# A change to a kernel

A Trainium2 kernel in raw Bass. Each change is traced through the code before it is run; then its result is given, and at the end why.

## The inputs

From the reference program:

~~~python
kernel_name = 'mk_flamingo_gated_d1_seqx_r4_ca9f71'
~~~

The reference program's inputs, by name, type and shape:

~~~text
x: float32 [4, 512, 256]
ctx_512: float32 [4, 1601, 128]
g_xattn: float32 [1]
g_ffn: float32 [1]
L0_xattn_Wk: float32 [256, 256]
L0_xattn_bk: float32 [256]
L0_xattn_Wq: float32 [256, 256]
L0_xattn_bq: float32 [256]
L0_xattn_Wv: float32 [256, 256]
L0_xattn_bv: float32 [256]
L0_xattn_Wck: float32 [128, 256]
L0_xattn_bck: float32 [256]
L0_xattn_Wcq: float32 [256, 256]
L0_xattn_bcq: float32 [256]
L0_xattn_Wcv: float32 [128, 256]
L0_xattn_bcv: float32 [256]
L0_xattn_Wp: float32 [256, 256]
L0_xattn_bp: float32 [256]
L0_ffn_sg: float32 [704, 256]
L0_ffn_su: float32 [704, 256]
L0_ffn_sd: float32 [256, 704]
L0_ffn_rg: float32 [7, 704, 256]
L0_ffn_ru: float32 [7, 704, 256]
L0_ffn_rd: float32 [7, 256, 704]
L0_ffn_wr: float32 [7, 256]
L0_ffn_rb: float32 [7]
~~~

## The kernel

This version passes the check below. Parts that the changes do not touch are left out, as marked.

~~~python
from contextlib import ExitStack
import numpy as np
import concourse.bass as bass
from concourse import mybir
F32 = mybir.dt.float32
BF16 = mybir.dt.bfloat16
U32 = mybir.dt.uint32
ACT = mybir.ActivationFunctionType
ALU = mybir.AluOpType
AX_X = mybir.AxisListType.X
P = 128
B, T, C = 4, 512, 256
TC, CC = 1601, 128
H, D = 16, 16
NB = 4
NS = NB + 2
NU = B * H
TT = T // P
NT = B * TT
# ... lines 20 to 22 left out
NE, I = 7, 704
# ... lines 24 to 27 left out
IT = len(CUTS)
# ... lines 29 to 38 left out
SCALE = float(D) ** -0.5
EPS = 1e-5
LOW = -1e30
KROWS = 6 * D
MROWS = 2
VW = 32
# ... lines 45 to 54 left out
BUF_AT = [0, 1024, 2048, 3072, 4096, 5120]
BUF_END = 6144
NG = len(GROUPS)
PHASES = [[(X, 0), (X, 1), (X, 2), (Y, 0)], [(X, 3), (X, 4), (X, 5), (Y, 1)],
          [(X, 6), (X, 7), (X, 8), (X, 12)], [(X, 9), (X, 10), (X, 11), (Y, 2), (Y, 3)]]
NPH = len(PHASES)
EXPS_BY = [2, 4, 6, NG]
MASKS_BY = [1, 2, 2, TT]
MASKED = [(0, 1), (1, 3), (2, 7), (3, 7)]
WHERE = {(c, kt): BUF_AT[BUFFER[g]] + c0 for g, grp in enumerate(GROUPS) for c, kt, c0 in grp}
NR = 4
VR = 2
NQ = 5
CROSS, SELF, REST_SUMS = (0, 1, 2), 3, 4
CPAD = CT * P
KSIZE, QSIZE = (T + CPAD) // 2, T
BACK = 4
DONE = NMAX - BACK
MAXED = NMAX + DONE
LN_SUMS_AT, LN_STD_AT, LN_ROWS_AT = [15, 20, 20, 20], [10, 15, 15, 15], [8, 11, 11, 11]
# ... lines 75 to 83 stand in the diff
            out.append(("values", 3))
        if g == 3:
            out += [("spare",), ("values", 0)]
        if g == 5:
            out.append(("values", 1))
        if g == 7:
            out += [("rest",), ("values", 2)]
    return out
PE_ORDER = schedule()
ENTRIES = [item for item in PE_ORDER if item[0] in ("max", "spare", "rest")]
RING = 3
assert len(ENTRIES) % RING == 0
XN_BANK = [0, 1, 4, 5, 6, 4, 5, 6]
GH = P // D
NGRP = NU // GH
BEGUN = GH - 2
TURNS = NGRP - 1
DENS_IN, RECIP_IN, SUMS_IN, OUT_IN, RECIP_AT = 3, 4, 6, 7, 6
assert GH % NR == 0 and BEGUN >= 2
def group_of(u):
    done = u - BEGUN
    return divmod(done, GH) if 0 <= done < GH * TURNS else (None, None)
def run_steps(step):
    for u in range(NU):
        step(u, u % NR, u > 0, u + 1 < NU, u + 2 < NU, *group_of(u))
FIRST_AHEAD = 16
AHEAD = 10
TURN_AHEAD = 4
# ... lines 112 to 114 left out
def program(nc, a):
    ctx = ExitStack()
    with ctx:
        def sb(name, shape, dt=F32):
            return ctx.enter_context(nc.sbuf_tensor(name, shape, dt))
        def sem(name):
            return ctx.enter_context(nc.semaphore(name))
        q_parts = nc.dram_tensor("q_parts", (NU, D, 3, 2 * T), BF16, kind="Internal").ap()
        k_parts = nc.dram_tensor("k_parts", (NU, D, 3, T + TC), BF16, kind="Internal").ap()
        o_parts = nc.dram_tensor("o_parts", (NU, NQ * VW, T), F32, kind="Internal").ap()
        recip_rows = nc.dram_tensor("recip_rows", (NGRP, 2, GH, T), F32, kind="Internal").ap()
        xn_rows = nc.dram_tensor("xn_rows", (NTOK, C), F32, kind="Internal").ap()
        ps = ctx.enter_context(nc.psum_tensor("ps", [P, 7, 512], F32))
        ps7 = ctx.enter_context(nc.psum_tensor("ps7", [P, 512], F32))
# ... lines 129 to 131 left out
        shared = sb("shared", [P, NT * C])
        xn = shared[:, :].rearrange("p (t c) -> p t c", t=NT)
        parts = [("values", NU * VT * D), ("big", B * TC), ("kst", (NR - 1) * KSIZE), ("qst", (NR - 1) * QSIZE),
                 ("vst", VR * VT * VW), ("wq", 6 * C), ("wck", C), ("wv", 2 * C), ("wcv", C), ("res", NB * 512)]
# ... lines 136 to 142 left out
        v_all = region("values").rearrange("p (u t d) -> p u t d", u=NU, t=VT)
# ... lines 144 to 161 left out
        st = sb("st", [P, NT, 6])
        mv = sb("mv", [P, NT, 2])
        sd = sb("sd", [P, NT])
        rs = sb("rs", [P, NT])
        work = sb("work", [P, 3 * 1024])
        cut = work[:, :].bitcast(BF16).rearrange("p (b i t) -> p b i t", b=NB, i=3)
        res = region("res").rearrange("p (b t) -> p b t", b=NB)
        assert KSIZE + QSIZE <= 6 * T
        kst = [region("kst")[:, r * KSIZE:(r + 1) * KSIZE] for r in range(NR - 1)]
        qst = [region("qst")[:, r * QSIZE:(r + 1) * QSIZE] for r in range(NR - 1)]
        kst.append(shared[:, 0:KSIZE])
        qst.append(shared[:, KSIZE:KSIZE + QSIZE])
        kst = [k.bitcast(BF16) for k in kst]
        qst = [q.bitcast(BF16).rearrange("p (i t) -> p i t", i=2) for q in qst]
        vst = region("vst").rearrange("p (r t w) -> p r t w", r=VR, t=VT)
        pr = big[:, 0:BUF_END]
        mx = sb("mx", [P, TT, NCH + 1])
        mneg = sb("mneg", [P, 2, TT])
        mcols = sb("mcols", [P, P], BF16)
        mparts = mcols[:, 0:MROWS * 2 * TT].rearrange("p (m i t) -> p m i t", m=MROWS, i=2)
# ... lines 182 to 188 stand in the diff
        cross_num = [shared[:, 6 * T:7 * T], shared[:, 7 * T:8 * T], region("wq")[:, 0:T]]
        wr_cols = sb("wr_cols", [P, 2, VW])
        router = sb("router", [P, 4 * NT * E8])
        lg, key, s1, s2 = [router[:, NT * E8 * i:NT * E8 * (i + 1)].rearrange("p (t e) -> p t e", t=NT)
                        for i in range(4)]
        logit_rows = wp[:, :, :].rearrange("p k c -> p (k c)")
        took = key
        m1 = sb("m1", [P, NT])
        m2 = sb("m2", [P, NT])
        km = sb("km", [P, NT])
        e2 = sb("e2", [P, NT])
        rd = sb("rd", [P, NT])
        weight = sb("weight", [P, TOP, NT])
        tile_expert = sb("tile_expert", [P, NSLOT], U32)
        slot_table = sb("slot_table", [P, NSLOT, 2], U32)
        slot_weight = router[:, 0:NSLOT]
        rt_end = [(NE - 1) * WE]
        def rt(*shape):
            n = int(np.prod(shape))
            o = rt_end[0]
# ... lines 209 to 217 left out
        before, ones, slot_of, bounds, below, tile_no, tile_begin, token_no, spare_row = [
            rconst[:, c0:c1] for c0, c1 in ROUTE_AT]
# ... lines 220 to 233 left out
        passed = lanes[:, 0:E8 * NT].rearrange("p (e t) -> p e t", e=E8)
        reached = lanes[:, E8 * NT:E8 * NT + NSLOT * (NE - 1)].rearrange("p (i e) -> p i e", i=NSLOT)
        LEAD = NT // 2
        running = lanes[:, 4 * P:4 * P + 2 * (LEAD + NT) * E8].rearrange("p (b t e) -> p b t e", b=2, t=LEAD + NT)
        table = rt(NSLOT)
        empty = rt(NSLOT)
        result_at = rt(NSLOT)
        back = rt(NSLOT)
        weights = arena[:, 0:(NE + 1) * WE].rearrange("p (e w) -> p e w", e=NE + 1)
        wgus = weights[:, SHARED, 0:4 * I].rearrange("p (k i) -> p k i", k=2)
        wds = weights[:, SHARED, 4 * I:WE].rearrange("p (i c) -> p i c", i=IT)
        hT = [work[:, :].rearrange("p (i t) -> p i t", i=IT),
              shared[:, 0:IT * T].rearrange("p (i t) -> p i t", i=IT)]
        HT_TILES = IT * T // C
        xg = wp
        yt = bv
        xgT = work[:, 0:4 * P].rearrange("p (b k t) -> p b k t", b=2, k=2)
        gate_s = work[:, 4 * P:4 * P + I].rearrange("p (c i) -> p c i", c=2)
        hid = work[:, 4 * P + I:4 * P + 2 * I].rearrange("p (c i) -> p c i", c=2)
        hidT = work[:, 4 * P + 2 * I:4 * P + 2 * I + IT * P].rearrange("p (i t) -> p i t", i=IT)
        names = ("loaded first_load early late masks_load x_first seq1 seq2 seq3 setup_done ln_done std_ready sqrt_done prep_mm prep_freed hi_done mid_done "
                 "split_done scr0 scr1 scr2 scr3 scr4 scr5 stack0 stack1 stack2 stack3 v_ready qk_done exp_done pv_done max_mm max_red mcols_clear "
                 "m_all m_hi m_split rows_tr rows_evac rows_ready masked o_evac o_written rest_evac rest_written parts_free den_in num_in den_half den_sum den_third num_half num_third num_sum recip_done recip_out recip_in y_cross y_self y_done dve_chain "
                 "pool_chain proj_mm xn_turned xn_freed x2_ready tanh_done bias_gated x_biased wr_ready logits_mm logits_out logits_turned gap_ready exp2_done "
                 "first_rows rows_out took_ready counts_mm counts_out lane_ready table_mm table_out "
                 "shared_load routed_load route_load up_mm silu_done h_done down_mm acc_done gathered0 gathered1 turned xT_ready "
                 "up2_mm silu2_done h2_done h_turned hT_ready down2_mm y_ready scattered based routed").split()
        S = {n: sem(n) for n in names}
        scr = [S[f"scr{i}"] for i in range(NS)]
        stack = [S[f"stack{i}"] for i in range(NR)]
        sequence = [S["x_first"], S["seq1"], S["seq2"], S["seq3"]]
        gathered = [S["gathered0"], S["gathered1"]]
        block = ctx.enter_context(nc.Block())
        def bank_of(*item):
            return (ps[:, 4, :], ps[:, 5, :], ps7[:, :])[ENTRIES.index(item) % RING]
        rows_bank = ps[:, 6, 0:P]
        def sequences(b0, b1):
            return (x[:, b0 * TT:b1 * TT, :], a["x"][b0 * T:b1 * T].rearrange("(t p) c -> p t c", p=P))
        first_cols = PREP_CHUNKS[0][1]
        first_loads = [
            (wck, a["Wck"]), (wcv, a["Wcv"]), (ctxT[:, 0:first_cols], a["ctxT"][:, 0:first_cols]), (bqk[:, :, :], a["bqk"]),
        ]
        early_loads = [
            (bv[:, :, :], a["bvp"]), (ctxT[:, first_cols:TC], a["ctxT"][:, first_cols:TC]),
        ]
        weight_loads = [
            (ident[:, :], a["ident"]),
            (wq[:, 0], a["Wq"].rearrange("(k p) c -> p k c", p=P)),
            (wq[:, 1], a["Wcq"].rearrange("(k p) c -> p k c", p=P)),
            (wq[:, 2], a["Wk"].rearrange("(k p) c -> p k c", p=P)),
            (wv, a["Wv"].rearrange("(k p) c -> p k c", p=P)),
        ]
        mask_loads = [(masks, a["masks"]), (gates[:, :], a["gates"])]
        late_loads = [
            (wp[:, :, :], a["Wp"].rearrange("(k p) c -> p k c", p=P)),
# ... lines 289 to 291 left out
        for b in range(1, B):
            later_loads.append((*sequences(b, b + 1), sequence[b]))
            for c0, c1 in ((b * TC, b * TC + TC // 2), (b * TC + TC // 2, (b + 1) * TC)):
                later_loads.append((ctxT[:, c0:c1], a["ctxT"][:, c0:c1], sequence[b]))
# ... lines 296 to 309 left out
        for b in range(B):
            rest = contexts[b][FIRST_AHEAD + TURN_AHEAD if b == 0 else AHEAD:] + (contexts[b + 1][:AHEAD] if b < B - 1 else [])
            section = mixed(rest, own[b])
            if b < B - 1:
                section = section[:-TURN_AHEAD] + turns[b + 1] + section[-TURN_AHEAD:]
            sections.append(section)
# ... lines 316 to 321 left out
        NSPLIT = len(split_of)
        SWITCH = min(s for n, s in split_of.items() if n >= len(sections[0]) + len(sections[1]))
        LOAD_AFTER = [*range(5), *range(6, 6 + 2 * (len(later_loads) - 8), 2)]
        LOAD_AFTER += [max(SWITCH, LOAD_AFTER[-1]) + 6 + 2 * i for i in range(3)]
        def cut_slot(s):
            if s % NS < NB:
                return cut[:, s % NS, :, :]
            at = (0 if s >= SWITCH else B - 1) * TC + (s % NS - NB) * (3 * T // 2)
            return ctxT[:, at:at + 3 * T // 2].bitcast(BF16).rearrange("p (i t) -> p i t", i=3)
        def res_slot(s):
            if s % NS < NB:
                return res[:, s % NS, :]
            b = 0 if s >= SWITCH else B - 1
            return xnT[:, b, s % NS - NB, :]
        def uses(k, before):
            return len(range(k, before, NS))
# ... lines 338 to 346 left out
        for n in split_of:
            if len(BIAS_AT) < NT and n > max(SETUP + 12, turn_at[len(BIAS_AT) // TT]):
                BIAS_AT.append(n)
# ... lines 350 to 357 left out
        def _(sp):
            for dst, src in first_loads:
                sp.dma_start(dst, src).then_inc(S["first_load"], 16)
            for dst, src in early_loads:
                sp.dma_start(dst, src).then_inc(S["early"], 16)
            dst, src = sequences(0, 1)
            sp.dma_start(dst, src).then_inc(S["x_first"], 16)
            for dst, src in weight_loads:
                sp.dma_start(dst, src).then_inc(S["loaded"], 16)
            RUNS = ((0, 48), (48, 80), (80, 96))
            def stack_load(u, r, run, q):
                d0, d1 = RUNS[run]
                n = (d1 - d0) // D
                if q:
                    dst = qst[r][d0:d1, :, :].rearrange("p i t -> p (i t)")
                    src = q_parts[bass.ds(u, 1), :, 0:n, :]
                else:
                    dst = kst[r][d0:d1, 0:T + TC]
                    src = k_parts[bass.ds(u, 1), :, 3 - n:3, :]
                sp.dma_start(dst, src.rearrange("a d i t -> (a i) d t")).then_inc(stack[r], 16)
# ... lines 378 to 381 left out
            first_stacks = [(r, r, run, q) for r in range(NR - 1) for run in range(3) for q in (True, False)]
            for n, p in enumerate(pieces):
# ... lines 384 to 387 left out
                i = s - (FIRST + NB)
                if i == 0:
                    for k in range(NS):
                        sp.wait_ge(scr[k], 16 * uses(k, FIRST))
                    sp.wait_ge(S["pool_chain"], 3 * NR)
                    sp.wait_ge(S["setup_done"], 1)
                if 0 <= i < len(first_stacks):
                    stack_load(*first_stacks[i])
                sp.wait_ge(S["split_done"], s + 1)
                sp.dma_start(scratch(b, t, hf, c0, c1), cut_slot(s)[:, :, 0:c1 - c0]).then_inc(scr[s % NS], 16)
                if s == LOAD_AFTER[-3]:
                    for k in range(NB, NS):
                        sp.wait_ge(scr[k], 16 * uses(k, SWITCH))
                if s in LOAD_AFTER:
                    dst, src, landed = later_loads[LOAD_AFTER.index(s)]
                    sp.dma_start(dst, src).then_inc(landed, 16)
            sp.wait_ge(S["pool_chain"], 3 * NR + 1)
            stack_loads(NR - 1, NR - 1)
            for k in range(NS):
                sp.wait_ge(scr[k], 16 * uses(k, NSPLIT))
            def sums_store(v):
                sp.wait_ge(S["o_evac"], v + 1)
# ... lines 410 to 416 stand in the diff
                sp.wait_ge(S["rest_written"], j * (16 * GH) + 16 * h1)
                heads = o_parts[bass.ds(j * GH + h0, h1 - h0)]
                for q in range(NQ):
                    src = heads[:, VW * q + D:VW * q + D + 1, :].rearrange("u a (d t) -> (u a) d t", t=DW)
                    sp.dma_start(den[h0 * D:h1 * D, q, :], src).then_inc(S["den_in"], 16)
            def num_load(j, q, h0=0, h1=GH):
                dst = [yT[:, j, :], *cross_num[0:2], self_num, cross_num[2]][q]
                sp.dma_start(dst[h0 * D:h1 * D, :], o_parts[bass.ds(j * GH + h0, h1 - h0)][:, VW * q:VW * q + D, :]
                             ).then_inc(S["num_in"], 16)
            def recip_store(j):
                sp.wait_ge(S["recip_done"], j + 1)
                for s in range(2):
                    sp.dma_start(recip_rows[bass.ds(j, 1), s, :, :].rearrange("a u (d t) -> (a u) d t", t=DW), recip[:, s, :]
                                 ).then_inc(S["recip_out"], 16)
            def recip_load(j):
                sp.wait_ge(S["recip_out"], j * 32 + 32)
                for s, dst in enumerate((cross_recip, self_recip)):
                    src = recip_rows[bass.ds(j, 1), s, :, :].rearrange("a u t -> (a u) t").unsqueeze(1)
                    sp.dma_start(dst, src.to_broadcast([GH, D, T])).then_inc(S["recip_in"], 16)
            def head(u, j, h, loads):
                sp.wait_ge(S["qk_done"], u * NG + NG)
                if loads:
                    stack_loads(u + NR, u % NR)
                if h == 2:
# ... lines 441 to 444 left out
                    num_load(j, 2)
                if h == 4:
                    num_load(j, SELF)
                    num_load(j, REST_SUMS)
                if h == 5:
                    recip_load(j)
                rest_store(u)
                sums_store(u)
                if h == 3:
                    recip_store(j)
            for u in range(NU - 2):
                head(u, *group_of(u), u + NR < NU)
                if u == NU - NR:
                    sp.dma_start(weights[:, SHARED, :], a["experts"][SHARED]).then_inc(S["shared_load"], 16)
            den_load(NGRP - 1, 0, GH - 2)
            for q in range(NQ):
                num_load(NGRP - 1, q, 0, GH - 2)
            rest_store(NU - 2)
            sums_store(NU - 2)
            den_load(NGRP - 1, GH - 2, GH - 1)
# ... lines 465 to 471 stand in the diff
            recip_store(NGRP - 1)
            recip_load(NGRP - 1)
            sp.wait_ge(S["pv_done"], NU * NPH)
            sp.dma_start(rconst, a["route"]).then_inc(S["route_load"], 16)
            for b in range(B):
                sp.wait_ge(S["ln_done"], NT + TT * (b + 1))
                sp.dma_start(xn_rows[b * T:(b + 1) * T].rearrange("(t p) c -> p t c", p=P),
                             xn[:, b * TT:(b + 1) * TT, :]).then_inc(S["first_rows" if b < B - 1 else "rows_out"], 16)
            sp.dma_start(a["out"][NTOK:NTOK + P], xn[:, NT - 1, :]).then_inc(S["rows_out"], 16)
            for e in range(NE - 1):
                sp.dma_start(weights[:, e, :], a["experts"][e]).then_inc(S["routed_load"], 16)
            sp.wait_ge(S["routed"], 1)
            sp.dma_start(weights[:, NE - 1, :], a["experts"][NE - 1]).then_inc(S["routed_load"], 16)
            for b in range(B):
                sp.wait_ge(S["acc_done"], b + 1)
                sp.dma_start(a["out"][b * T:(b + 1) * T].rearrange("(t p) c -> p t c", p=P),
                             x[:, b * TT:(b + 1) * TT, :]).then_inc(S["based"], 16)
            sp.wait_ge(S["based"], 16 * B)
            sp.wait_ge(S["scattered"], 16 * NSLOT)
        @block.tensor
        def _(pe):
# ... lines 493 to 520 left out
            def bank_free(u, *item):
# ... lines 522 to 525 left out
                if before[0] == "rest" and step >= 0:
                    pe.wait_ge(S["rest_evac"], step + 1)
                if before[0] == "max":
                    n = step * NMAX + (before[1] + 1)
                    if n > 0:
                        pe.wait_ge(S["max_red"], min(n, NU * NMAX - MAXED))
            def max_piece(u, r, c):
                bank_free(u, "max", c)
                v, piece, slot = (u + 1, c + DONE, r + 1) if c < BACK else (u + 2, c - BACK, r + 2)
                max_product(v, slot % NR, piece, bank_of("max", c)).then_inc(S["max_mm"], 1)
            def max_rows(v, out):
                pe.wait_ge(S["m_split"], v + 1)
                pe.matmul(out, mcols[:, :], identb[:, :],
                          start=True, stop=True).then_inc(S["rows_tr"], 1)
            pe.wait_ge(S["first_load"], FIRST_LOADS)
            for n, p in enumerate(pieces):
# ... lines 542 to 547 left out
                if n == ROWS_AT:
                    max_rows(0, ps7[:, 0:P])
                if b > 0 and n == begin[b]:
                    pe.wait_ge(sequence[b], 48)
                if p[0] == "max":
                    _, v, c = p
                    if v == 0 and c == 0:
                        pe.wait_ge(S["pool_chain"], 3 * NR)
# ... lines 556 to 574 left out
                else:
# ... lines 576 to 580 left out
                    else:
                        k0 = (t - TT) * P
                        kn = min(P, TC - k0)
                        mm = pe.matmul(bk[0:kn, 0:C], ctxT[:, b * TC + k0:b * TC + k0 + kn], wcv[:, :],
# ... lines 585 to 599 left out
            def values(u, r, phase):
                pe.wait_ge(S["exp_done"], u * NG + EXPS_BY[phase])
                pe.wait_ge(S["masked"], u * TT + MASKS_BY[phase])
                for cross, kt in PHASES[phase]:
                    c0 = WHERE[cross, kt]
                    if cross and kt == CT - 1:
                        mm = pe.matmul(bank_of("rest")[P - VW:P, :], vst[0:CTAIL, r % VR, TT + kt, :], pr[0:CTAIL, c0:c0 + T],
                                       start=True, stop=True, skip_group_check=True)
                    else:
                        first = 0 if cross else kt * P
                        q = kt % 3 if cross else SELF
                        mm = pe.matmul(ps[32 * q:32 * q + VW, 6, first:T], vst[:, r % VR, TT + kt if cross else kt, :],
# ... lines 612 to 614 left out
            def step(u, r, prev, nxt, nxt2, group=None, h=None):
                for item in PE_ORDER:
                    if item[0] == "score":
                        g = item[1]
                        if item[2] == 0:
                            if g == 0:
                                pe.wait_ge(S["rows_ready"], u * 16 + 16)
# ... lines 622 to 624 left out
                    elif item[0] == "values" and item[1] == NPH - 1:
                        if prev:
                            values(u - 1, (r - 1) % NR, NPH - 1)
                    elif item[0] == "values":
                        if item[1] == 2:
                            bank_free(u, "rest")
                        if item[1] == 0:
                            pe.wait_ge(S["v_ready"], u + 1)
                            if nxt:
                                pe.wait_ge(S["rows_evac"], u + 2)
                            elif prev:
                                pe.wait_ge(S["o_evac"], u)
                        values(u, r, item[1])
                    elif item[0] == "rows" and nxt:
                        if prev:
                            pe.wait_ge(S["o_evac"], u)
                        max_rows(u + 1, rows_bank)
                    elif item[0] == "max":
                        c = item[1]
                        if c < BACK and nxt:
                            max_piece(u, r, c)
                        elif c >= BACK and nxt2:
                            if c == BACK:
                                r2 = (r + 2) % NR
                                pe.wait_ge(stack[r2], (u + 2 - r2) * (96 // NR) + 96)
                            max_piece(u, r, c)
                if u == 1:
                    pe.wait_ge(S["pool_chain"], 3 * NR + 3)
            pe.wait_ge(S["prep_freed"], len(pieces))
            run_steps(step)
            values(NU - 1, (NU - 1) % NR, NPH - 1)
            def logits():
                pe.wait_ge(S["wr_ready"], 1)
                pe.wait_ge(S["xn_freed"], 2 * B)
                for k in range(2):
                    for b in range(B):
                        mm = pe.matmul(ps7[VW * b:VW * (b + 1), :], wr_cols[:, k, :], xnT[:, b, k, :],
                                       start=(k == 0), stop=(k == 1), skip_group_check=True)
                mm.then_inc(S["logits_mm"], 1)
            def turn_logits():
                pe.wait_ge(S["logits_out"], 1)
                for t in range(TT):
                    mm = pe.transpose(ps7[:, t * P:(t + 1) * P], logit_rows[:, t * P:(t + 1) * P], ident[:, :])
                mm.then_inc(S["logits_turned"], 1)
            pe.wait_ge(S["late"], LATE)
            pe.wait_ge(S["max_red"], NU * NMAX - MAXED)
            pe.wait_ge(S["rows_evac"], NU)
            def project(b):
                pe.wait_ge(S["y_done"], 2 * b + 2)
                for t in range(b * TT, (b + 1) * TT):
                    bk = ps[:, 4 + t % 3, 0:C]
                    if t == 2:
                        pe.wait_ge(S["o_evac"], NU)
# ... lines 678 to 690 left out
            def shared_up(tb, it0=0, it1=IT):
                for it in range(it0, it1):
                    k0 = tb * IT + it
                    if k0 >= 2:
                        pe.wait_ge(S["h_done"], k0 - 1)
                    elif k0 == 0:
                        pe.wait_ge(S["xn_freed"], 2)
                    for j, w0 in enumerate((it * P, I + REST + it * P) if it < WHOLE else (it * P,)):
                        for k in range(2):
                            mm = pe.matmul(ps[:, 2 * (k0 % 2) + j, :], wgus[:, k, w0:w0 + P],
# ... lines 701 to 719 left out
            def fill_table(c):
                for n in range(4 * c, 4 * c + 4):
                    pe.wait_ge(S["lane_ready"], n + 1)
                    for j in range(4):
                        mm = pe.matmul(ps7[:, 0:2 * NSLOT], in_lane[:, n % 2, j, :], row_in[:, 4 * (n % 4) + j, :],
# ... lines 725 to 752 left out
            def turn_hidden(i):
                for c in range(2):
                    pe.wait_ge(S["h2_done"], i * 2 + (c + 1))
                    bank = ps[:, 6, :] if c == 0 else ps7
# ... lines 757 to 812 left out
            e = expert_of(NSLOT - 1)
            turn(NSLOT - 1, 1, e, ahead=False)
            for half in range(2):
                down(NSLOT - 1, e, half)
        @block.scalar
        def _(act):
            def deviations(k, b0, b1):
                act.wait_ge(S["std_ready"], k)
                act.activation(sd[:, b0 * TT:b1 * TT], sd[:, b0 * TT:b1 * TT], ACT.Sqrt).then_inc(S["sqrt_done"], 1)
            def first_part(n):
                _, b, t, hf, c0, c1 = pieces[n]
                s = split_of[n]
                act.wait_ge(S["prep_mm"], n + 1)
                if s >= NS:
                    act.wait_ge(scr[s % NS], 16 * (s // NS))
                act.activation(cut_slot(s)[:, place_of(t)[0], 0:c1 - c0], ps[:, n % 7, 0:c1 - c0], ACT.Identity,
                               bias=bqk[:, t, hf:hf + 1]).then_inc(S["hi_done"], 1)
            def second_part(n):
                _, b, t, hf, c0, c1 = pieces[n]
                s = split_of[n]
# ... lines 833 to 843 stand in the diff
            act.wait_ge(S["first_load"], FIRST_LOADS)
            splits = sorted(split_of)
            first_part(splits[0])
            for n, n_next in zip(splits, splits[1:]):
# ... lines 848 to 854 stand in the diff
                if n < SETUP + 7 <= n_next:
                    act.wait_ge(S["masks_load"], MASKS)
                    act.activation(tg[:, :], gates[:, :], ACT.Tanh).then_inc(S["tanh_done"], 1)
# ... lines 858 to 869 stand in the diff
                    act.wait_ge(S["o_written"], u * 16 - 16)
                act.activation(osb[:, :], ps[:, 6, :], ACT.Copy).then_inc(S["o_evac"], 1)
            def step(u, r, prev, nxt, nxt2, group=None, h=None):
                for g in range(NG):
                    act.wait_ge(S["qk_done"], u * NG + (g + 1))
                    if g == 2 and prev:
                        act.wait_ge(S["pv_done"], u * NPH)
                    if g == 6:
                        act.wait_ge(S["pv_done"], u * NPH + 2)
                    n = sum(width(c, kt) for c, kt, _ in GROUPS[g])
                    c0 = BUF_AT[BUFFER[g]]
                    act.activation(pr[:, c0:c0 + n],
# ... lines 882 to 890 stand in the diff
            run_steps(step)
# ... lines 892 to 898 stand in the diff
                for n in (2 * b, 2 * b + 1):
                    act.wait_ge(S["xn_turned"], n + 1)
                    act.activation(xnT[:, b, n % 2, :], ps[:, XN_BANK[n], :], ACT.Copy).then_inc(S["xn_freed"], 1)
            def shared_silu(tb, it0=0, it1=IT):
                for it, (i0, m) in [*enumerate(SHARED_CUTS)][it0:it1]:
                    k0 = tb * IT + it
                    if it == 0 and tb >= 2:
                        act.wait_ge(S["down_mm"], tb - 1)
                    if it == 0 and tb == 1:
# ... lines 908 to 914 stand in the diff
                        act.wait_ge(S["y_done"], NGRP)
                    act.wait_ge(S["up_mm"], k0 + 1)
                    act.activation(hT[tb % 2][0:m, it, :], ps[0:m, 2 * (k0 % 2), :], ACT.Silu).then_inc(S["silu_done"], 1)
            deviations(1 + B, 0, 1)
            deviations(2 + B, 1, 2)
            xn_out(0)
            shared_silu(0, 0, 1)
            deviations(3 + B, 2, 3)
            shared_silu(0, 1, 2)
            deviations(4 + B, 3, 4)
            shared_silu(0, 2, IT)
            for b in range(1, B):
                xn_out(b)
            shared_silu(1, 0, 1)
            act.wait_ge(S["logits_mm"], 1)
            act.activation(logit_rows, ps7[:, :], ACT.Copy).then_inc(S["logits_out"], 1)
            shared_silu(1, 1, IT)
            act.wait_ge(S["gap_ready"], 1)
            act.activation(e2[:, :], e2[:, :], ACT.Exp).then_inc(S["exp2_done"], 1)
            act.wait_ge(S["counts_mm"], 1)
            act.activation(running[:, 0, LEAD:, :].rearrange("p t e -> p (t e)"), ps[:, 6, NT * E8:2 * NT * E8], ACT.Copy
# ... lines 936 to 939 left out
            act.activation(table, ps7[:, 0:NSLOT], ACT.Copy)
            act.activation(slot_weight[:, :], ps7[:, NSLOT:2 * NSLOT], ACT.Copy).then_inc(S["table_out"], 1)
            def turn(i):
# ... lines 943 to 945 left out
                for c in range(2):
                    act.wait_ge(S["h_turned"], i * 2 + (c + 1))
                    bank = ps[:, 6, :] if c == 0 else ps7
                    m = CUTS[2][1]
                    act.activation(hidT[:, 3 * c:3 * c + 2, :].rearrange("p i t -> p (i t)"), bank[:, 0:2 * P], ACT.Copy)
                    act.activation(hidT[0:m, 3 * c + 2, :], bank[0:m, 2 * P:3 * P], ACT.Copy).then_inc(S["hT_ready"], 1)
# ... lines 952 to 955 left out
        def _(pool):
# ... lines 957 to 959 left out
            pool.memset(vst[:, :, :, D + 1:VW], 0.0).then_inc(S["pool_chain"], 1)
            pool.wait_ge(S["pool_chain"], 2)
            pool.memset(vst[:, :, :, D:D + 1], 1.0).then_inc(S["pool_chain"], 1)
# ... lines 963 to 970 left out
            for r in range(NR - 1):
# ... lines 972 to 990 left out
            def value_copy(v, r):
                src = v_all[:, bass.ds(v, 1), :, :]
                pool.tensor_copy(vst[:, r % VR:r % VR + 1, :, 0:D], src).then_inc(S["v_ready"], 1)
            def den_sums(j):
                pool.wait_ge(S["den_in"], 16 * NQ * (j + (3 if j == NGRP - 1 else 1)))
                pool.tensor_tensor(den[:, 0, :], den[:, 0, :], den[:, 1, :], ALU.add).then_inc(S["den_half"], 1)
                pool.tensor_tensor(den[:, 2, :], den[:, 2, :], den[:, REST_SUMS, :], ALU.add).then_inc(S["den_third"], 1)
                pool.wait_ge(S["den_half"], j + 1)
                pool.wait_ge(S["den_third"], j + 1)
                pool.tensor_tensor(den[:, 2, :], den[:, 0, :], den[:, 2, :], ALU.add).then_inc(S["den_sum"], 1)
            def group_out(j):
                return yT[:, bass.ds(j, 1), :].rearrange("p a t -> p (a t)")
            def num_sums(j):
                y = group_out(j)
                pool.wait_ge(S["num_in"], 16 * NQ * (j + (3 if j == NGRP - 1 else 1)))
                pool.tensor_tensor(y, y, cross_num[0], ALU.add).then_inc(S["num_half"], 1)
                pool.tensor_tensor(cross_num[1], cross_num[1], cross_num[2], ALU.add).then_inc(S["num_third"], 1)
                pool.wait_ge(S["num_half"], j + 1)
                pool.wait_ge(S["num_third"], j + 1)
                pool.tensor_tensor(y, y, cross_num[1], ALU.add).then_inc(S["num_sum"], 1)
                pool.wait_ge(S["num_sum"], j + 1)
            def outputs(j):
                y = group_out(j)
                pool.wait_ge(S["recip_in"], j * 32 + 32)
                pool.tensor_tensor(y, y, cross_recip, ALU.mult).then_inc(S["y_cross"], 1)
                pool.tensor_tensor(self_num, self_num, self_recip, ALU.mult).then_inc(S["y_self"], 1)
                pool.wait_ge(S["y_cross"], j + 1)
                pool.wait_ge(S["y_self"], j + 1)
                pool.tensor_tensor(y, y, self_num, ALU.add).then_inc(S["y_done"], 1)
                pool.wait_ge(S["y_done"], j + 1)
                pool.nop(nofuse=True).then_inc(S["parts_free"], 1)
            def mask(u, n0, n1):
                for n in range(n0, n1):
                    kt, g = MASKED[n]
                    exps = pr[:, WHERE[Y, kt]:WHERE[Y, kt] + P]
                    pool.wait_ge(S["exp_done"], u * NG + (g + 1))
                    pool.affine_select(out=exps, in_=exps, pattern=[[1, P]], compare_op=ALU.is_ge, fill=0.0, base=0,
                                       channel_multiplier=-1).then_inc(S["masked"], 1)
                    pool.wait_ge(S["masked"], u * TT + (n + 1))
            def step(u, r, prev, nxt, nxt2, group=None, h=None):
                mask(u, 0, 1)
                if nxt:
                    if prev:
                        pool.wait_ge(S["pv_done"], u * NPH)
# ... lines 1035 to 1047 stand in the diff
            fill_rows(NR - 1, 3 * NR)
            pool.nop(nofuse=True).then_inc(S["parts_free"], 1)
            run_steps(step)
            den_sums(NGRP - 1)
            num_sums(NGRP - 1)
            outputs(NGRP - 1)
            def gather(i):
                if i >= 2:
                    pool.wait_ge(S["turned"], i - 1)
                pool.indirect_dma_start(out=xg[:, i % 2, :], out_offset=None, in_=xn_rows,
                                        in_offset=bass.IndirectOffsetOnAxis(slot_table[:, i, 0:1], 0)
                                        ).then_inc(gathered[i % 2], 16)
            def scatter(i):
                if i:
                    pool.wait_ge(S["scattered"], i * 16)
                else:
                    pool.wait_ge(S["based"], 16 * B)
                pool.wait_ge(S["y_ready"], i + 1)
                pool.indirect_dma_start(out=a["out"], out_offset=bass.IndirectOffsetOnAxis(slot_table[:, i, 1:2], 0),
                                        in_=yt[:, i % 2, :], in_offset=None, compute_op=ALU.add).then_inc(S["scattered"], 16)
            pool.wait_ge(S["first_rows"], 16 * (B - 1))
            pool.wait_ge(S["rows_out"], 32)
# ... lines 1070 to 1078 left out
        def _(dve):
            chain = [0]
            def link(ins):
                chain[0] += 1
                ins.then_inc(S["dve_chain"], 1)
                dve.wait_ge(S["dve_chain"], chain[0])
# ... lines 1085 to 1096 left out
            def reduce_bank(v, c, out):
                piece = MAX_PIECES[c]
                if c == 0 and v:
                    dve.wait_ge(S["m_all"], v)
                if piece[0] == "pair" and v:
                    dve.wait_ge(S["m_split"], v)
# ... lines 1103 to 1111 left out
            def reduce_piece(u, c):
                dve.wait_ge(S["max_mm"], u * NMAX + (c + 1))
                v, piece = (u + 1, c + DONE) if c < BACK else (u + 2, c - BACK)
                reduce_bank(v, piece, bank_of("max", c)).then_inc(S["max_red"], 1)
            def max_parts(v, i):
                if i == 0:
                    if v:
                        dve.wait_ge(S["max_red"], v * NMAX + (NMAX - MAXED))
                    dve.tensor_reduce(mneg[:, 1, :], mx[:, :, :], AX_X, ALU.max).then_inc(S["m_all"], 1)
                if i == 1:
                    dve.wait_ge(S["m_all"], v + 1)
                    dve.tensor_scalar(mparts[:, 0, :, :], mneg[:, :, :], -1.0, None, ALU.mult).then_inc(S["m_hi"], 1)
                if i == 2:
                    dve.wait_ge(S["m_hi"], v + 1)
                    dve.scalar_tensor_tensor(out=mparts[:, 1, :, :], in0=mneg[:, :, :], scalar=-1.0,
                                             in1=mparts[:, 0, :, :], op0=ALU.mult, op1=ALU.subtract
                                             ).then_inc(S["m_split"], 1)
# ... lines 1129 to 1183 left out
            def reciprocals(j):
                dve.wait_ge(S["den_sum"], j + 1)
                dve.reciprocal(recip[:, :, :], den[:, 2:4, :]).then_inc(S["recip_done"], 1)
            def step(u, r, prev, nxt, nxt2, group=None, h=None):
                for c in range(NMAX):
                    if nxt if c < BACK else nxt2:
                        reduce_piece(u, c)
                    if c == BACK - 1 and nxt:
# ... lines 1192 to 1196 left out
            def shared_hidden(tb, it0=0, it1=IT):
                for it, (i0, m) in [*enumerate(SHARED_CUTS)][it0:it1]:
                    k0 = tb * IT + it
                    dve.wait_ge(S["silu_done"], k0 + 1)
                    up = ps[0:m, 2 * (k0 % 2) + 1, :] if it < WHOLE else ps[m:2 * m, 2 * (k0 % 2), :]
# ... lines 1202 to 1215 left out
                if t % TT == 0:
                    dve.wait_ge(S["sqrt_done"], 1 + B + t // TT)
                    link(dve.reciprocal(rs[:, t:t + TT], sd[:, t:t + TT]))
                scale_rows(t)
            def residual(t):
                dve.wait_ge(S["proj_mm"], t + 1)
                dve.scalar_tensor_tensor(out=x[:, t, :], in0=ps[:, 4 + t % 3, 0:C], scalar=tg[:, 0:1], in1=x[:, t, :],
                                         op0=ALU.mult, op1=ALU.add).then_inc(S["x2_ready"], 1)
            def second_norm(t0, t1):
                for t in range(t0, t1):
                    residual(t)
                    if t > t0:
                        tail_stats(t - 1)
                    if t == t0 + TT:
                        for s in range(t0, t):
                            tail_scale(s)
                    if t == TT + 1:
                        reciprocals(NGRP - 1)
                tail_stats(t1 - 1)
                for t in range(t1 - TT, t1):
# ... lines 1236 to 1241 stand in the diff
            shared_hidden(0, 2, IT)
            shared_hidden(1, 0, 1)
            link(dve.memset(lg[:, :, NE:E8], -3e38))
            dve.wait_ge(S["late"], LATE)
            dve.wait_ge(S["logits_turned"], 1)
            for b in range(B):
                ins = dve.tensor_tensor(lg[:, b * TT:(b + 1) * TT, 0:NE],
                                        ps7.rearrange("p (t b w) -> p t b w", t=TT, b=B)[:, :, b, 0:NE],
                                        rb[:, 0:NE].unsqueeze(1).to_broadcast([P, TT, NE]), ALU.add)
            link(ins)
            def first_largest(src, m, s):
                full = [P, NT, E8]
                link(dve.tensor_reduce(m[:, :], src[:, :, :], AX_X, ALU.max))
                link(dve.tensor_tensor(s[:, :, :], src[:, :, :], m[:, :].unsqueeze(2).to_broadcast(full), ALU.is_equal))
                link(dve.tensor_tensor(key[:, :, :], s[:, :, :], desc[:, :].unsqueeze(1).to_broadcast(full), ALU.mult))
                link(dve.tensor_reduce(km[:, :], key[:, :, :], AX_X, ALU.max))
                link(dve.tensor_tensor(s[:, :, :], key[:, :, :], km[:, :].unsqueeze(2).to_broadcast(full), ALU.is_equal))
            first_largest(lg, m1, s1)
            shared_hidden(1, 1, 2)
            link(dve.scalar_tensor_tensor(out=lg[:, :, :], in0=s1[:, :, :], scalar=-3e38, in1=lg[:, :, :],
# ... lines 1262 to 1383 left out
def kernel(**inputs):
# ... lines 1385 to 1400 left out
        for it, (i0, m) in enumerate(cuts):
# ... lines 1402 to 1409 left out
    experts.append(expert_weights(i["sg"], i["su"], i["sd"], SHARED_CUTS))
# ... lines 1411 to 1430 left out
~~~

## The check

Each version is built for the chip and then run in the instruction-level simulator with its race detector on. The run must end, and the outputs must be finite and agree with the reference within bounds. A version can fail by a data race, a semaphore race, a deadlock, NaN or inf, wrong values, a read of memory that it has not written, or a refusal by the build. The simulator fills memory that was never written with NaN and refuses most reads of bytes that still belong to an earlier tile.

## Change 1, to the kernel above

~~~diff
--- before.py
+++ after.py
@@ -75,9 +75,9 @@
 def schedule():
     out = []
     for g in range(NG):
-        out.append(("max", 2 * g))
         if g == 3:
             out.append(("rows",))
+        out.append(("max", 2 * g))
         out += [("score", g, i) for i in range(len(GROUPS[g]))]
         out.append(("max", 2 * g + 1))
         if g == 1:
@@ -182,7 +182,7 @@
         rowst = sb("rowst", [MROWS * 2 * TT, P], BF16)
         osb = work[:, 2 * T:3 * T]
         DW = T // D
-        restsb = work[:, T:2 * T]
+        restsb = [shared[:, (4 + i) * T:(5 + i) * T] for i in range(2)]
         den = work[:, 0:NQ * DW].rearrange("p (q t) -> p q t", q=NQ)
         recip = work[:, NQ * DW:(NQ + 2) * DW].rearrange("p (s t) -> p s t", s=2)
         cross_recip, self_recip, self_num = [work[:, i * T:(i + 1) * T] for i in (3, 4, 5)]
@@ -410,7 +410,7 @@
                 sp.dma_start(o_parts[v, 0:P, :], osb).then_inc(S["o_written"], 16)
             def rest_store(v):
                 sp.wait_ge(S["rest_evac"], v + 1)
-                sp.dma_start(o_parts[v, P:P + D + 1, :], restsb[P - VW:P - VW + D + 1, :]).then_inc(S["rest_written"], 16)
+                sp.dma_start(o_parts[v, P:P + D + 1, :], restsb[v % 2][P - VW:P - VW + D + 1, :]).then_inc(S["rest_written"], 16)
             def den_load(j, h0=0, h1=GH):
                 sp.wait_ge(S["parts_free"], j + 1)
                 sp.wait_ge(S["o_written"], j * (16 * GH) + 16 * h1)
@@ -465,7 +465,7 @@
             for q in range(NQ):
                 num_load(NGRP - 1, q, GH - 2, GH - 1)
             sp.wait_ge(S["rest_evac"], NU)
-            sp.dma_start(cross_num[2][P - D:P, :], restsb[P - VW:P - VW + D, :]).then_inc(S["num_in"], 16)
+            sp.dma_start(cross_num[2][P - D:P, :], restsb[(NU - 1) % 2][P - VW:P - VW + D, :]).then_inc(S["num_in"], 16)
             sp.wait_ge(S["o_evac"], NU)
             for q, dst in enumerate([yT[:, NGRP - 1, :], *cross_num[0:2], self_num]):
                 sp.dma_start(dst[P - D:P, :], osb[VW * q:VW * q + D, :]).then_inc(S["num_in"], 16)
@@ -833,11 +833,12 @@
                 act.wait_ge(S["prep_freed"], n + 1)
                 act.activation(cut_slot(s)[:, place_of(t)[1], 0:c1 - c0], res_slot(s)[:, 0:c1 - c0], ACT.Copy
                                ).then_inc(S["mid_done"], 1)
-            def rows(v, r, out):
+            def rows_out(v, out):
                 act.wait_ge(S["rows_tr"], v + 1)
                 if v:
                     act.wait_ge(S["rows_ready"], v * 16)
                 act.activation(rowst[:, :], out[0:MROWS * 2 * TT, 0:P], ACT.Copy).then_inc(S["rows_evac"], 1)
+            def rows_load(v, r):
                 act.wait_ge(S["rows_evac"], v + 1)
                 act.dma_start(qst[r][KROWS:KROWS + MROWS, :, :].rearrange("p i t -> p (i t)"), rowst[:, :]
                               ).then_inc(S["rows_ready"], 16)
@@ -848,7 +849,8 @@
                 first_part(n_next)
                 second_part(n)
                 if n < ROWS_AT <= n_next:
-                    rows(0, 0, ps7)
+                    rows_out(0, ps7)
+                    rows_load(0, 0)
                 for b in range(B):
                     if n < turn_at[b] - LN_STD_AT[b] <= n_next:
                         deviations(1 + b, b, b + 1)
@@ -858,12 +860,9 @@
             second_part(splits[-1])
             def rest_out(u):
                 act.wait_ge(S["pv_done"], u * NPH + 3)
-                if u == 0:
-                    for k in range(NB):
-                        act.wait_ge(scr[k], 16 * uses(k, NSPLIT))
-                else:
-                    act.wait_ge(S["rest_written"], u * 16)
-                act.activation(restsb[P - VW:P, :], bank_of("rest")[P - VW:P, :], ACT.Copy).then_inc(S["rest_evac"], 1)
+                if u >= 2:
+                    act.wait_ge(S["rest_written"], (u - 1) * 16)
+                act.activation(restsb[u % 2][P - VW:P, :], bank_of("rest")[P - VW:P, :], ACT.Copy).then_inc(S["rest_evac"], 1)
             def sums_out(u):
                 act.wait_ge(S["pv_done"], u * NPH)
                 if u > 1:
@@ -882,9 +881,14 @@
                                    ps[:, 2 * (g % 2):2 * (g % 2) + 2, :].rearrange("p b n -> p (b n)")[:, 0:n],
                                    ACT.Exp, scale=SCALE).then_inc(S["exp_done"], 1)
                     if g == 1 and prev:
+                        if u == 1:
+                            for k in range(NB):
+                                act.wait_ge(scr[k], 16 * uses(k, NSPLIT))
                         sums_out(u)
+                    if g == 1 and nxt:
+                        rows_out(u + 1, rows_bank)
                     if g == 2 and nxt:
-                        rows(u + 1, (r + 1) % NR, rows_bank)
+                        rows_load(u + 1, (r + 1) % NR)
                 rest_out(u)
             for k in range(NB, NS):
                 act.wait_ge(scr[k], 16 * uses(k, NSPLIT))
@@ -892,7 +896,7 @@
             sums_out(NU)
             act.wait_ge(S["o_evac"], NU)
             for q in range(NQ):
-                src, row = (restsb, P - VW + D) if q == REST_SUMS else (osb, VW * q + D)
+                src, row = (restsb[(NU - 1) % 2], P - VW + D) if q == REST_SUMS else (osb, VW * q + D)
                 act.dma_start(den[P - D:P, q, :], src[row:row + 1, :].rearrange("a (d t) -> a d t", t=DW)
                               ).then_inc(S["den_in"], 16)
             def xn_out(b):
@@ -908,7 +912,7 @@
                         act.wait_ge(S["first_rows"], 16 * (HT_TILES // TT))
                     if k0 == 0:
                         act.wait_ge(S["recip_out"], 32 * NGRP)
-                    if k0 == 1:
+                    if k0 == 2:
                         act.wait_ge(S["den_in"], 16 * NQ * (NGRP + 2))
                         act.wait_ge(S["num_in"], 16 * NQ * (NGRP + 2))
                     if k0 == 3:
@@ -1035,13 +1039,13 @@
                     value_copy(u + 1, (r + 1) % NR)
                     pool.wait_ge(S["v_ready"], u + 2)
                 mask(u, 1, 2)
-                mask(u, 2, TT)
                 if h == DENS_IN:
                     den_sums(group)
                 if h == SUMS_IN:
                     num_sums(group)
                 if h == OUT_IN:
                     outputs(group)
+                mask(u, 2, TT)
             pool.wait_ge(S["prep_freed"], len(pieces))
             value_copy(0, 0)
             pool.wait_ge(S["v_ready"], 1)
@@ -1236,6 +1240,8 @@
                     tail_scale(t)
             second_norm(0, 2 * TT)
             shared_hidden(0, 0, 1)
+            dve.wait_ge(S["num_in"], 16 * NQ * (NGRP + 2))
+            dve.wait_ge(S["den_in"], 16 * NQ * (NGRP + 2))
             second_norm(2 * TT, 3 * TT)
             shared_hidden(0, 1, 2)
             second_norm(3 * TT, NT)
~~~

### Trace

1. The diff, hunk by hunk.
 - `schedule()`: in g = 3, `("rows",)` goes before `("max", 6)`.
 - `restsb`: one buffer `work[T:2T]` becomes two, `shared[4T:5T]` and `shared[5T:6T]`.
 - `rest_store`, the last `num_in` DMA and the last `den_in` DMA index `restsb` by unit parity.
 - `rows` is split into `rows_out` (`rows_evac`) and `rows_load` (`rows_ready`); in `step` the first moves to g = 1.
 - `rest_out`: the `scr` wait leaves; the `rest_written` wait goes from `u * 16` to `(u - 1) * 16`, from u = 2.
 - `step` on ScalarE: at u = 1 the `scr` wait stands before `sums_out`.
 - `shared_silu`: the `den_in`/`num_in` waits go from k0 = 1 to k0 = 2.
 - Pool `step`: `mask(u, 2, TT)` goes after the group sums.
 - VectorE: full `num_in` and `den_in` waits precede `second_norm(2 * TT, 3 * TT)`.

2. Schedule and `rows_out`. Does ScalarE at g = 1 wait on something that PE can only do after exp 2? `rows_out(u + 1)` waits for `rows_tr`, given by PE at the start of g = 3. Before that PE issues score groups 0 to 2 and max pieces 0 to 5. Group 2 reuses the two score banks of group 0, whose exp is done. `max_rows` needs `m_split`, which VectorE gives, and `o_evac >= u`, and `sums_out(u)` stands above `rows_out` in the same g = 1. The exact score waits are left out, but exp 0 and exp 1 are both issued by then. No cycle shows.

3. `rows_bank` is `ps[:, 6, 0:P]`. PE writes it after `o_evac >= u`, so the old sums are out. `values(u, r, 0)` waits for `rows_evac >= u + 2`, so the rows are out before the bank is written again. `rowst` is guarded by `rows_ready >= v * 16` in `rows_out`, and `rows_load` waits for `rows_evac` before its DMA. `("rows",)` is not in `ENTRIES`, so the bank ring is unchanged.

4. Place of the new `restsb`. `shared` holds 16 * 256 = 4096 words. Stack slot 3 uses 0 to 1088 + 512 = 1600. `cross_num[0:2]` uses 3072 to 4096. The new buffers take 2048 to 3072: no overlap during the units. In the preparation these words were xn tiles 8 to 11, read by PE transposes. `rest_out(0)` waits for `pv_done >= 3`, from a matmul later on PE, and the Trainium skill's TensorE page states that matmuls complete in program order. That use is closed.

5. The moved `scr` wait. It protected `work` from stores of the cut slots. The first ScalarE write into `work` is now `osb` in `sums_out(1)`, directly behind the wait at u = 1. `rest_out(0)` no longer writes `work`.

6. The `rest_written` wait, by hand. One semaphore counts every store: `sp.dma_start(o_parts[v, P:P + D + 1, :], restsb[v % 2]...).then_inc(S["rest_written"], 16)`.
 - u = 0 and u = 1: `rest_out` waits for no store; buffers 0 and 1 are filled.
 - SP issues store 0 in `head(0)` after `rest_evac >= 1`, then store 1 in `head(1)` after `rest_evac >= 2`. Nothing between them waits for `rest_written`.
 - u = 2: ScalarE waits for `rest_written >= 16`, then overwrites `restsb[0]`, the source of store 0.

7. Can store 1 meet that wait for store 0? ScalarE raises `rest_evac` to 2 at the end of step 1, and reaches `rest_out(2)` a whole step later; SP can have issued store 1 meanwhile. Both are then in flight on one semaphore. The Trainium skill's DMA page states that completion is not first-in first-out per issuing engine, and that two DMAs in flight sharing a semaphore let a wait for the earlier one pass on the later one's increments. So 16 can be made of increments of both stores, or of store 1's alone.

8. Does another line order store 0 before store 1? `rest_store(1)` waits only for `rest_evac`. `sums_store(0)` waits for `o_evac`, which comes from ScalarE and not from a store. In the old version `rest_out(1)` waited for `rest_written >= 16` before `rest_evac` could reach 2, so only one store was ever out. That removed wait was the order.

9. A middle trip, u = 20: the wait is for 304, which should mean stores 0 to 18. `rest_out(19)` proved 288, stores 0 to 17 at best, and stores 18 and 19 may both be out. `den_load` makes SP wait for `rest_written` once a group, which covers only the units next to it. At u = 63 the wait is for 992, stores 0 to 61, while store 62 may also have been issued. The ambiguity recurs.

10. Other shared semaphores in the printed code. `o_written` is waited at `u * 16 - 16` before the next `osb` fill, so one store is out at a time. `scr`, `stack`, `sequence` and `gathered` are split by slot, and `first_rows` is kept apart from `rows_out`. The new `rest_written` wait is an intermediate count with two DMAs out.

11. Pool move. `den_sums` in unit u now precedes masks 2 and 3. `sums_store(u)` needs values phase 3, hence those masks, so would Pool wait on something SP issues after `sums_store(u)`? Lines 441 to 444 are left out, but the printed loads stand ahead of the stores in `head`. `outputs` at h = 7 needs `recip_load` from h = 5, two units earlier. No cycle is visible.

12. The tail. `shared_silu` k0 = 1 writes `work[T:2T]`, now unused there; k0 = 2 writes the bytes of `osb` and has the waits. VectorE writes xn tiles 8 to 11 over `restsb` only after both full counts, 16 * 5 * 10 = 800 each. The last `den_load` waits for `rest_written` 7 * 128 + 112 = 1008, all 63 stores, so those readers are covered. The increments come from SP and ScalarE before the last `recip_store`, and VectorE has issued its last `reciprocals` by then. No deadlock.

13. Weighing. Placement, tail and row split hold. The fault is `act.wait_ge(S["rest_written"], (u - 1) * 16)` from u = 2: two unordered stores can meet it. The ambiguous wait is first met at `rest_out(2)`. The forecast is a semaphore race; the remaining doubt is whether the checker treats stores of one queue as ordered.

Verdict before the run: it fails with a semaphore race (chance of passing: 14 in 100).

### Result

The version failed with a semaphore race.

~~~text
SemaphoreRace: Activation (I-9038) waits for semaphore $145 rest_written >= 16, which can be met by SP (I-240) (incremented it to 16) and also by SP (I-251) (incremented it to 32): on hardware the wait may pass after either.
~~~

## Trying a fix

Step 7 found it: the message's `rest_written >= 16` is `rest_out(2)`'s wait; 16 stands for store 0 and 32 for store 1, both issued by SP without order. Making SP wait before each later store supplies that order and keeps both `restsb` buffers.

~~~diff
--- before.py
+++ after.py
@@ -411,4 +411,6 @@
             def rest_store(v):
                 sp.wait_ge(S["rest_evac"], v + 1)
+                if v:
+                    sp.wait_ge(S["rest_written"], v * 16)
                 sp.dma_start(o_parts[v, P:P + D + 1, :], restsb[v % 2][P - VW:P - VW + D + 1, :]).then_inc(S["rest_written"], 16)
             def den_load(j, h0=0, h1=GH):
~~~

Store v now begins after the v earlier stores have given `v * 16`. At `rest_out(u)`, store u - 1 can add only after `(u - 1) * 16` is complete, so its increments are ordered after the counted ones. SP waits only for stores it has already issued, so this adds no cycle, and the totals in `den_load` stay exact. The remaining risk is a fault in the moved rows, masks or tail that the first message hid. Chance of passing: 85 in 100.

The patched version passed the check.

The run confirms the forecast in the simulator; the patched version was not run on a chip. The patch cures the fault: when store v is issued, all v earlier stores have given their full count, so no later increment can fill the wait in `rest_out`. It keeps both buffers and the reuse wait one turn late, but gives up having two rest stores in flight.

## Why change 1 failed

The rule is in the Trainium skill's DMA page: completion is not FIFO per issuing engine, and in-flight DMAs sharing a semaphore can fill each other's count. For DMA stores such as these, an uncounted increment is harmless only when it is ordered after the wait or after the counted increments. Before the change, the wait for `u * 16` in `rest_out(u)` stood before `rest_evac` could release the next store.

On a chip too the wait on `rest_written` alone does not show that store 0 has landed (not run). If the 17-row pattern gives one engine, two issued stores post 30 at once.

The trace in hindsight. The forecast before the first run was right, and steps 6 to 8 decided it.

Recounted: 304 is 19 stores, 288 is 18, 992 is 62, 1008 is 63, and 16 * 5 * 10 is 800. The word ranges in `shared` also hold. One example in step 9 is false. Before `rest_store(NU - 2)`, SP runs `den_load(NGRP - 1, 0, GH - 2)`, which waits for `rest_written` 7 * 128 + 96 = 992, so store 62 is issued only after stores 0 to 61 have landed, and the wait for 992 at u = 63 is not ambiguous. The example at u = 20 holds, and the verdict does not rest on u = 63.

Step 2 leaned on unprinted score waits, step 4's "read by PE transposes" on unprinted preparation lines, and step 11 on the hidden part of `head`. The patched version keeps those parts unchanged, so they pass in the simulator. The result settles step 13's doubt for these two stores: the checker does not treat their increments as ordered, although SP issues both. Step 1 calls the `num_in` DMA that reads `restsb` the last one, but the four `num_in` DMAs from `osb` follow it in the code; nothing in the verdict rests on that.

To carry over. When a buffer fed to DMA stores is doubled and its reuse wait relaxed by one turn, check whether two stores can now be in flight on the one semaphore whose intermediate count is waited for.
